# A change to a kernel

A Trainium2 kernel in raw Bass. Each change is traced through the code before it is run; then its result is given, and at the end why.

## The inputs

From the reference program:

~~~python
kernel_name = 'mk_adaln_d2_jaxref_r8_28c836'
~~~

The reference program's inputs, by name, type and shape:

~~~text
L0_attn_x: float32 [8, 256, 128]
L0_attn_w_qkv: float32 [384, 128]
L0_attn_w_gated: float32 [128, 128]
L0_attn_w_proj: float32 [128, 128]
L0_attn_gn_weight: float32 [128]
L0_attn_gn_bias: float32 [128]
L0_ffn_Wg: float32 [128, 8]
L0_ffn_W1: float32 [8, 128, 512]
L0_ffn_b1: float32 [8, 512]
L0_ffn_W2: float32 [8, 512, 128]
L0_ffn_b2: float32 [8, 128]
L0_c: float32 [8, 128]
L0_wmod: float32 [128, 768]
L1_attn_Wq: float32 [128, 128]
L1_attn_Wk: float32 [128, 128]
L1_attn_Wv: float32 [128, 128]
L1_attn_Wo: float32 [128, 128]
L1_ffn_router_w: float32 [8, 128]
L1_ffn_router_b: float32 [8]
L1_ffn_gate_w: float32 [8, 512, 128]
L1_ffn_up_w: float32 [8, 512, 128]
L1_ffn_down_w: float32 [8, 128, 512]
L1_c: float32 [8, 128]
L1_wmod: float32 [128, 768]
~~~

## The kernel

This version passes the check below. Parts that the changes do not touch are left out, as marked.

~~~python
from contextlib import ExitStack
from itertools import zip_longest
import numpy as np
import concourse.bass as bass
from concourse import mybir
F32 = mybir.dt.float32
BF16 = mybir.dt.bfloat16
I32 = mybir.dt.int32
U32 = mybir.dt.uint32
ALU = mybir.AluOpType
ACT = mybir.ActivationFunctionType
AX_X = mybir.AxisListType.X
P = 128
NB, T, C = 8, 256, 128
H, HD = 16, 8
E, F = 8, 512
TOK = NB * T
NT = TOK // P
KT = T // P
FK = F // P
CHOICES = 2
TILES = (CHOICES * TOK + E * (P - 1)) // P
RING = 4
EPS = 1e-5
FLOOR = 0.25
BIG = 3.0e38
PARTS = 3
HALF_ROWS = 64
# ... lines 29 to 35 stand in the diff
TWO_ONES = float(np.array([0x3F803F80], np.uint32).view(np.float32)[0])
CONST_COLS = [("ident", P), ("causal", P), ("same_head", P),
              ("head_avg", P), ("before", P), ("iota", P), ("expert_id", P), ("restart", P),
              ("quad", 4), ("stack_heads", 8), ("steps128", 16), ("trash", TILES), ("tile_id", 32), ("pid1", 1)]
CONST_AT, _o = {}, 0
for _n, _w in CONST_COLS:
    CONST_AT[_n] = (_o, _o + _w)
    _o += _w
CONST_N = _o
D_MAJOR = np.arange(C).reshape(H, HD).T.reshape(-1)
def shape_constants():
    out = np.zeros((P, CONST_N), np.float64)
    rotary = np.zeros((2, P, 2 * T), np.float64)
    def put(name, value):
        a, b = CONST_AT[name]
        out[:, a:b] = value
    p = np.arange(P)
    d, h = p % HD, p // HD
# ... lines 54 to 69 left out
    put("stack_heads", (p % HALF_ROWS - MAX_ROW)[:, None] // 2 == np.arange(HH)[None, :])
# ... lines 71 to 81 left out
LAYER0_TOTAL = {
    **dict.fromkeys(("x_t_ps", "h_t", "v_ps", "x_mid", "out_ps", "w_out", "o_t", "h_mul",
                     "h2_ps", "h2_t", "logits_ps", "logits", "qk_ps", "var", "rstd",
                     "mix3_", "mixed_x", "v_"), NB),
    **dict.fromkeys(("stats", "mv", "xh", "h_tok", "mix1_", "mixed"), 2 * NB),
# ... lines 87 to 92 left out
    "pv_": 4 * NB, "slot_ps": CHOICES * NT, "hot_lane": CHOICES * NT, "hot_vals": 2, "gb_bc": 16,
    **{f"mod_bc{r}": 16 * NB // 4 for r in range(4)},
    "h_stored": 16 * NB // 2, "pair_in": 32 * NB // 2,
# ... lines 96 to 103 left out
        for base in (name[:at], name[:at - 1]):
# ... lines 105 to 114 left out
def at_least(eng, sem, count, base=0):
    if count > 0:
        eng.wait_ge(sem, count + base)
def cnt(b):
    return max(0, min(b + 1, NB))
def adaln_layers(nc, ins, out):
    ctx = ExitStack()
    with ctx:
# ... lines 123 to 127 left out
        sem = Named(lambda name: handle["%s%s" % split_layer(name)[::2]])
        base = Named(lambda name: LAYER0_TOTAL[split_layer(name)[0]] * split_layer(name)[1]
                     if split_layer(name)[0] in LAYER0_TOTAL else 0)
        X = sb("X", [NT, C])
        consts = sb("consts", [CONST_N])
        c_t = sb("c_t", [2, NB])
        sc_t = sb("sc_t", [2, NB])
        mod_pad = sb("mod_pad", [P])
        mod_t = mod_pad[:, 0:2 * 6 * NB].rearrange("p (l k b) -> p l k b", l=2, k=6)
# ... lines 137 to 161 left out
        h_tok = sb("h_tok", [2, KT, C])
# ... lines 163 to 167 left out
        stack_q = sb("stack_q", [STACKS, H * T], BF16)
        stack_k = sb("stack_k", [STACKS, H * T], BF16)
# ... lines 170 to 180 left out
        o_t = sb("o_t", [2, T])
        mod_bc = sb("mod_bc", [4, 3 * C])
        gb_bc = sb("gb_bc", [NB, C])
        w_out = sb("w_out", [2, C])
        row_max = sb("row_max", [KT, H])
        max_parts = sb("max_parts", [2, KT, 2 * H], BF16)
        den_inv = sb("den_inv", [4, 8])
        logits = sb("logits", [E, NT])
# ... lines 189 to 219 left out
        gate_tmp = sb("gate_tmp", [3, 2 * 2, NB])
        neg_mask = sb("neg_mask", [P], BF16)
        def guests(host, host_dt, layout):
            axes = "abcd"[:len(host.shape) - 1]
            flat = host[(slice(None),) * len(host.shape)]
# ... lines 225 to 240 left out
        v_wide = [g for host in (stack_q, stack_k) for g in guests(host[:, STACKS - 2, :], BF16, [([KT, H * 32], F32)] * 2)]
        (mod_w,) = guests(stack_q[:, STACKS - 1, :], BF16, [([2, 6 * C], F32)])
        (sgate,) = guests(stack_q[:, STACKS - 1, :], BF16, [([6, T], F32)])
        (w_now,) = guests(stack_q[:, STACKS - 1, :], BF16, [([2, 2, F], F32)])
        hid_t, hid_g = guests(stack_k[:, STACKS - 1, :], BF16, [([2, F], F32)] * 2)
        rotary, w_qks, w_gate, state, k_tok = guests(
            stack_k[:, STACKS - 1, :], BF16, [([2, 2 * T], F32), ([2 * C], F32), ([C], F32), ([C], F32), ([C], F32)])
        y_mix, y_mix2, y_mix3, max_t = guests(qk, F32, [([KT, C], F32)] * 3 + [([2, T], BF16)])
        (v_y_t,) = guests(y_t, F32, [([KT, 8 * 48], F32)])
        y_keep, v_y_pad, y_tok = guests(y_pad, F32, [([2, 2 * T], F32), ([KT, 8 * 48], F32), ([KT, C], F32)])
        (q_half,) = guests(stack_q[:, 0:2, :], BF16, [([STACKS, HH * T], BF16)])
        (k_half,) = guests(stack_k[:, 0:2, :], BF16, [([STACKS, HH * T], BF16)])
# ... lines 253 to 263 left out
        bank = [ctx.enter_context(nc.psum_tensor(f"bank{i}", [P, 512], F32)) for i in range(4)]
        pair = [ctx.enter_context(nc.psum_tensor(f"pair{i}", [P, 1024], F32)) for i in range(2)]
        P0, P1, P2, Y0 = bank
        HIDDEN = P1[:, :], P2[:, :]
        UP = Y0[:, :], pair[0][:, 0:512]
        Y_ROWS = pair[0][:, 512:512 + C], pair[1][:, 0:C]
        parts_d = dram("parts_d", [2, 2, PARTS, 2, HD, H * T], BF16)
# ... lines 271 to 273 left out
        def const(name):
            a, b = CONST_AT[name]
            return consts[:, a:b]
        block = ctx.enter_context(nc.Block())
        def exp_cells(g):
            s0, t0 = ((0, 0), (0, P), (P, P))[g % 3]
            return [(4 * (g // 3) + n, s0, t0, P) for n in range(4)]
        def is_diagonal(g):
            return g % 3 != 1
        def diagonals(b, g):
            return 8 * b + sum(is_diagonal(i) for i in range(g + 1))
        def half_bank(g):
            return pair[1][:, (g % 2) * 512:(g % 2 + 1) * 512]
        LAG = {0: dict(scores=1, back=2, route=3, last=4, logits=4), 1: dict(max_rows=2, mods=3, back=4, logits=5, last=5)}
        def stages(l, s):
            got = {"front": s, "next": s + 1} | {k: s - v for k, v in LAG[l].items()}
            return {k: (b if 0 <= b < NB else None) for k, b in got.items()}
# ... lines 291 to 297 stand in the diff
        def _(sp):
            xv = ins["x"].rearrange("b (k p) c -> p (b k) c", p=P)
            sp.dma_start(X[:, 0:KT, :], xv[:, 0:KT, :]).then_inc(sem["x_in0"], 16)
            for l in range(2):
                sp.dma_start(mod_w[:, l, :], ins[f"wmod{l}"]).then_inc(sem["mod_in"], 16)
            sp.dma_start(consts[:, :], ins["consts"]).then_inc(sem["consts_in"], 16)
            sp.dma_start(w_qk[:, :], ins["w_qk0"]).then_inc(sem["attn_in"], 16)
            sp.dma_start(w_qks[:, :], ins["w_qks"]).then_inc(sem["attn_in"], 16)
            sp.dma_start(w_v[:, :], ins["w_v0"]).then_inc(sem["attn_in"], 16)
            sp.dma_start(w_gate[:, :], ins["w_gate"]).then_inc(sem["attn_in"], 16)
            sp.dma_start(rotary[:, :, :], ins["rotary"].rearrange("a p t -> p a t")).then_inc(sem["rotary_in"], 16)
            sp.dma_start(X[:, KT:NT, :], xv[:, KT:NT, :]).then_inc(sem["x_in1"], 16)
            sp.dma_start(w_proj[:, :], ins["w_proj0"]).then_inc(sem["late_in"], 16)
            sp.dma_start(gn[:, :], ins["gn"]).then_inc(sem["late_in"], 16)
            sp.dma_start(router_w[:, 0, :], ins["router_w0"]).then_inc(sem["late_in"], 16)
            sp.dma_start(router_w[:, 1, :], ins["router_w1"]).then_inc(sem["late_in"], 16)
            sp.dma_start(router_b[:, :], ins["router_b"].rearrange("(a e) -> a e", a=1).broadcast_to((P, E)))\
              .then_inc(sem["late_in"], 16)
            def store_h(l, b):
                sp.wait_ge(sem[f"h_tok{l}"], base[f"h_tok{l}"] + 2 * (b + 1))
                sp.dma_start(h_d[l][b * T:(b + 1) * T, :].rearrange("(k p) c -> p k c", p=P), h_tok[:, b % 2])\
                  .then_inc(sem[f"h_stored{l}_{b % 2}"], 16)
            def store_parts(l, b):
                sp.wait_ge(sem[f"part3_{l}"], base[f"part3_{l}"] + b + 1)
                d = parts_d[l, b % 2]
                at_least(sp, sem[f"stacked{l}_{b % 2}"], 192 * (b // 2), base[f"stacked{l}_{b % 2}"])
                sp.dma_start(d.rearrange("a s d (h t) -> (d h) (a s) t", t=T),
                             parts[:, b % 2, :, :].rearrange("p a (s t) -> p (a s) t", s=2))\
                  .then_inc(sem[f"parts_out{l}_{b % 2}"], 16)
            def load_stacks(l, b):
                d = parts_d[l, b % 2]
                sp.wait_ge(sem[f"parts_out{l}_{b % 2}"], base[f"parts_out{l}_{b % 2}"] + 16 * (b // 2 + 1))
                at_least(sp, sem["scores_exp"], SLOTS * cnt(b - STACKS))
# ... lines 331 to 337 stand in the diff
                          .then_inc(sem[f"stacked{l}_{b % 2}"], 16)
                        k_src = d[k_part, 1, :, heads]
                        if n > 1:
                            k_src = k_src.unsqueeze(1).broadcast_to((HD, n, HH * T))
# ... lines 342 to 355 stand in the diff
                        sp.wait_ge(sem[f"scattered{r}_{l}"],
                                   base[f"scattered{r}_{l}"] + LAYER0_TOTAL[f"scattered{r}"])
                at_least(sp, sem[f"mixed{l}"], 2 * cnt(b - 2), base[f"mixed{l}"])
                src = ye_d[l][0:CHOICES * TOK, :].rearrange("(a b k p) c -> b p a k c", a=CHOICES, k=KT, p=P)[b]
                for a in range(CHOICES):
                    sp.dma_start(y_pair[:, b % 2, a], src[:, a]).then_inc(sem[f"pair_in{l}_{b % 2}"], 16)
            def mod_of(l, kinds, b):
                rows = mod_d[0:2 * 6 * NB, :].rearrange("(l k b) c -> l k b c", l=2, k=6)
                return rows[l:l + 1, kinds, b, :]
            def load_mod(l, b):
                at_least(sp, sem[f"h_tok{l}"], 2 * cnt(b - 4), base[f"h_tok{l}"])
                if b == 0:
                    sp.wait_ge(sem["mod_stored"], 16)
                    if l == 1:
                        sp.wait_ge(sem["h_tok0"], 2 * NB)
                sp.dma_start(mod_bc[:, b % 4, :].rearrange("p (k c) -> p k c", k=3),
                             mod_of(l, slice(2, 5), b).broadcast_to((P, 3, C))).then_inc(sem[f"mod_bc{b % 4}_{l}"], 16)
            def load_gb(l):
                if l == 1:
                    sp.wait_ge(sem["mix3_0"], NB)
                sp.dma_start(gb_bc[:, :, :], mod_of(l, 5, slice(0, NB)).broadcast_to((P, NB, C))).then_inc(sem[f"gb_bc{l}"], 16)
            sp.wait_ge(sem["mod_rows"], 1)
            sp.dma_start(mod_d, mod_rows[:, :]).then_inc(sem["mod_stored"], 16)
            for s in STEPS[0]:
                b = stages(0, s)
                if b["scores"] is not None:
                    load_mod(0, b["scores"])
                    if b["scores"] == 0:
                        load_gb(0)
                if b["route"] is not None:
                    store_h(0, b["route"])
            sp.wait_ge(sem["v_ps0"], NB)
            sp.dma_start(w_qk[:, :], ins["w_qk1"]).then_inc(sem["w1_in"], 16)
            sp.dma_start(w_v[:, :], ins["w_v1"]).then_inc(sem["w1_in"], 16)
            sp.wait_ge(sem["w_out0"], NB)
            sp.dma_start(w_proj[:, :], ins["w_proj1"]).then_inc(sem["w1_in"], 16)
            for s in STEPS[1]:
                b = stages(1, s)
                if s == -1:
                    load_pair(0, 0)
                    load_pair(0, 1)
                elif s + 2 < NB:
# ... lines 398 to 411 stand in the diff
                sp.wait_ge(sem[f"scattered{r}_1"], base[f"scattered{r}_1"] + LAYER0_TOTAL[f"scattered{r}"])
            n = NT // LAST_LOADS
            src = ye_d[1][0:CHOICES * TOK, :].rearrange("(a h i p) c -> h p a i c", a=CHOICES, h=LAST_LOADS, p=P)
            for h in range(LAST_LOADS):
                for a in range(CHOICES):
                    sp.dma_start(last_pair[:, a, h * n:(h + 1) * n, :], src[h, :, a]).then_inc(sem[f"last_in{h}"], 16)
            for b in range(NB):
                sp.wait_ge(sem["mixed_x1"], base["mixed_x1"] + b + 1)
                sp.dma_start(ov[:, b], X[:, b * KT:(b + 1) * KT, :]).then_inc(sem["stored"], 16)
            sp.wait_ge(sem["stored"], 16 * NB)
        @block.tensor
        def _(pe):
            def transpose_x(l, b):
                pe.wait_ge(sem[f"xh{l}_0"], base[f"xh{l}_0"] + 2 * (b + 1))
                if b == 0 and l == 0:
                    pe.wait_ge(sem["consts_in"], 16)
                for k in range(KT):
# ... lines 429 to 438 left out
            def project_qks(b):
# ... lines 440 to 442 left out
                for side in range(2):
                    i = pe.matmul(P1[:, side * T:(side + 1) * T], w_qks[:, side * C:(side + 1) * C], h_t[:, b % 2],
# ... lines 445 to 453 left out
            def retention_scores(b, g):
# ... lines 455 to 458 left out
                for n in range(2):
                    rows = slice(32 * (2 * (g % 2) + n), 32 * (2 * (g % 2) + n + 1))
                    i = pe.matmul(pair[g % 2][:, n * 512:(n + 1) * 512].rearrange("p (j t) -> p j t", j=4),
                                  qk[rows, b % 3, T + ch * P:T + (ch + 1) * P], q_heads[b % 2][rows, :, ch * P:(ch + 1) * P],
# ... lines 463 to 478 left out
            def keys_to_tokens(b):
# ... lines 480 to 482 left out
                pe.transpose(P1[:, 0:P], qk[:, b % 3, T:T + P], const("ident")).then_inc(sem["k_tok_ps"], 1)
# ... lines 484 to 502 left out
            def project_out(l, b):
                pe.wait_ge(sem[f"o_t{l}"], base[f"o_t{l}"] + b + 1)
                pe.wait_ge(sem[f"w_out{l}"], base[f"w_out{l}"] + b + 1)
                for k in range(KT):
                    i = pe.matmul(P1[:, k * P:(k + 1) * P], o_t[:, b % 2, k * P:(k + 1) * P], w_out[:, b % 2, :],
                                  start=True, stop=True)
                i.then_inc(sem[f"out_ps{l}"], 1)
            def transpose_h2(l, b):
                pe.wait_ge(sem[f"h_tok{l}"], base[f"h_tok{l}"] + 2 * (b + 1))
                for k in range(KT):
                    i = pe.transpose(P0[:, k * P:(k + 1) * P], h_tok[:, b % 2, k], const("ident"))
                i.then_inc(sem[f"h2_ps{l}"], 1)
            def route_logits(l, b):
                pe.wait_ge(sem[f"h2_t{l}"], base[f"h2_t{l}"] + b + 1)
                if b == 0 and l == 0:
                    pe.wait_ge(sem["late_in"], 16 * 5)
                for k in range(KT):
                    i = pe.matmul((P2, P0)[l][:, k * E:(k + 1) * E], h2_t[:, k * P:(k + 1) * P], router_w[:, l, :],
                                  start=True, stop=True)
                i.then_inc(sem[f"logits_ps{l}"], 1)
            pe.wait_ge(sem["mod_in"], 32)
            pe.wait_ge(sem["silu_c"], 1)
            for l in range(2):
                for k in range(6):
                    i = pe.matmul(P2[:, (6 * l + k) * NB:(6 * l + k + 1) * NB], mod_w[:, l, k * C:(k + 1) * C],
                                  sc_t[:, l, :], start=True, stop=True)
            i.then_inc(sem["mod_t_ps"], 1)
            for s in STEPS[0]:
                b = stages(0, s)
                a, m, z, y = b["front"], b["scores"], b["back"], b["route"]
# ... lines 533 to 545 left out
                if s == 0:
                    pe.wait_ge(sem["mod_t"], 8)
                    pe.transpose(P1[:, 0:P], mod_pad[:, :], const("ident")).then_inc(sem["mod_rows_ps"], 1)
# ... lines 549 to 575 left out
                if y is not None:
# ... lines 577 to 582 left out
                    route_logits(0, y)
            def routing(l):
# ... lines 585 to 593 left out
                pe.matmul(P1[:, 0:E], ones_b[:, :], total_b[:, :], start=True, stop=True).then_inc(sem[f"counts_ps{l}"], 1)
# ... lines 595 to 642 left out
            def max_scores(b, g):
# ... lines 644 to 646 left out
                at_least(pe, sem["maxed"], SLOTS * b + g - 1)
                r = b % STACKS
                a, t0, keys, heads = max_cells(g)
                rows = slice(a * HALF_ROWS, a * HALF_ROWS + MAX_ROW)
                for n, h in enumerate(heads):
                    yield pe.matmul(ps[:, n * keys:(n + 1) * keys], q_half[rows, r, h * T + t0:h * T + t0 + P],
                                    k_half[rows, r, h * T:h * T + keys], start=(n == 0), stop=False,
                                    skip_group_check=True)
            def max_mask(b, g):
                _, _, keys, heads = max_cells(g)
                blocks = half[0][g % 2].rearrange("p (n s) -> p n s", n=len(heads))[:, :, keys - P:keys]
                pe.matmul(blocks, ident_b[:, :], neg_mask[:, :].unsqueeze(1).broadcast_to((P, len(heads), P)), start=False,
                          stop=True, skip_group_check=True).then_inc(sem["scores_max"], 1)
            def exp_scores(b, g):
                ps = half[1][g % 2]
                if g == 0:
                    pe.wait_ge(sem[f"max_in{b % 2}"], 32 * (b // 2 + 1))
                at_least(pe, sem["exped"], SLOTS * b + g - 1)
                r = b % STACKS
                for n, (h, s0, t0, cols) in enumerate(exp_cells(g)):
                    rows, at = slice(h // HH * HALF_ROWS, (h // HH + 1) * HALF_ROWS), h % HH * T
                    i = pe.matmul(ps[:, n * cols:(n + 1) * cols], k_half[rows, r, at + s0:at + s0 + P],
                                  q_half[rows, r, at + t0:at + t0 + cols], start=True, stop=True)
                    if n == 3:
                        i.then_inc(sem["scores_exp"], 1)
                    yield i
            def softmax_pv(b, g):
# ... lines 674 to 677 left out
                else:
                    pe.wait_ge(sem["exped"], SLOTS * b + g + 1)
# ... lines 680 to 682 left out
                for n, (h, s0, t0, cols) in enumerate(exp_cells(g)):
                    at = 48 * (4 * a + n) + 16 * j
                    out = 2 * t0 + a * P
                    i = pe.matmul(bank[32 * n:32 * n + 32, out:out + P], v_packed[b % 4][:, s0 // P, at:at + 32],
                                  probs[:, g % 4, n * P:(n + 1) * P], start=(g == 0), stop=(g == SLOTS - 1),
                                  skip_group_check=True)
                i.then_inc(sem["pv_1"], 1)
            def max_to_rows(b):
                pe.wait_ge(sem["max_parts"], 2 * (b + 1))
                for k in range(KT):
                    i = pe.transpose(P0[0:2 * H, k * 64:(k + 1) * 64].bitcast(BF16), max_parts[:, b % 2, k], ident_b[:, :])
                i.then_inc(sem["max_t_ps"], 1)
            def output_by_token(b):
                pe.wait_ge(sem["softmax_y"], b + 1)
                for k in range(4):
                    i = pe.transpose(P1[:, k * P:(k + 1) * P], y_keep[:, b % 2, k * P:(k + 1) * P], const("ident"))
                i.then_inc(sem["y_tok_ps"], 1)
            def output_by_channel(b):
                pe.wait_ge(sem["y_tok"], b + 1)
                for k in range(KT):
                    i = pe.transpose(P1[:, k * P:(k + 1) * P], y_tok[:, k, :], const("ident"))
                i.then_inc(sem["o_t_ps"], 1)
            for s in STEPS[1]:
                b = stages(1, s)
                a, mx, z, y = b["front"], b["max_rows"], b["back"], b["logits"]
                for g in range(SLOTS):
                    w, i = group_at(s, g, EXP_LEAD - 1)
                    m, j = group_at(s, g, MAX_LEAD - 1)
                    for _ in zip_longest(exp_scores(w, i) if w is not None else (), max_scores(m, j) if m is not None else ()):
                        pass
                    if m is not None:
                        max_mask(m, j)
                    w, i = group_at(s, g, EXP_LEAD + 1)
                    if w is not None:
# ... lines 717 to 749 stand in the diff
        def _(ve):
            def norm_stats(l, which, b):
                tag = f"{l}_{which}"
                for k in range(KT):
                    ve.bn_stats(stats[:, which, k], X[:, b * KT + k, :]).then_inc(sem[f"stats{tag}"], 1)
                ve.wait_ge(sem[f"stats{tag}"], base[f"stats{tag}"] + 2 * (b + 1))
                for k in range(KT):
                    ve.bn_aggr(mv[:, which, k], stats[:, which, k]).then_inc(sem[f"mv{tag}"], 1)
                ve.wait_ge(sem[f"mv{tag}"], base[f"mv{tag}"] + 2 * (b + 1))
                ve.tensor_scalar(var_eps[:, which, :], mv[:, which, :, 1], EPS, None, ALU.add).then_inc(sem[f"var{tag}"], 1)
            def norm_apply(l, which, b):
                tag = f"{l}_{which}"
                ve.wait_ge(sem[f"rstd{tag}"], base[f"rstd{tag}"] + b + 1)
                if which == 0:
                    at_least(ve, sem[f"x_t_ps{l}"], cnt(b - 2), base[f"x_t_ps{l}"])
                else:
                    at_least(ve, sem[f"h_mul{l}"], cnt(b - 2), base[f"h_mul{l}"])
# ... lines 767 to 769 left out
            def read_logits(l, b):
                ve.wait_ge(sem[f"logits_ps{l}"], base[f"logits_ps{l}"] + b + 1)
                dst = logits[:, :, b * KT:(b + 1) * KT].rearrange("p e k -> p k e")
                src = (P2, P0)[l][:, 0:KT * E].rearrange("p (k e) -> p k e", e=E)
                if l == 0:
                    ve.tensor_copy(dst, src).then_inc(sem[f"logits{l}"], 1)
                else:
                    ve.tensor_tensor(dst, src, router_b[:, :].unsqueeze(1).broadcast_to((P, KT, E)), ALU.add)\
                      .then_inc(sem[f"logits{l}"], 1)
            def add_to_x(l, b):
                ve.wait_ge(sem[f"out_ps{l}"], base[f"out_ps{l}"] + b + 1)
                xs = X[:, b * KT:(b + 1) * KT, :]
                ve.tensor_tensor(xs, P1[:, 0:T].rearrange("p (k c) -> p k c", k=KT), xs, ALU.add)\
                  .then_inc(sem[f"x_mid{l}"], 1)
            def mask_scores(b, g):
# ... lines 785 to 788 left out
                ve.tensor_tensor(probs[:, 2 * (g % 2):2 * (g % 2) + 2, :].rearrange("p a (n t) -> p (a n) t", t=P),
                                 pair[g % 2][:, :].rearrange("p (n t) -> p n t", t=P),
                                 const("causal").unsqueeze(1).broadcast_to((P, 8, P)), ALU.mult).then_inc(sem["masked"], 1)
# ... lines 792 to 818 left out
            def rotate(b):
# ... lines 820 to 825 left out
                ve.tensor_tensor(rot[:, 1], P1[:, :], rotary[:, 1], ALU.mult).then_inc(sem["rot_b"], 1)
# ... lines 827 to 841 left out
            raw = kinds(P2[:, 0:2 * 6 * NB].rearrange("p (l k b) -> p l k b", l=2, k=6))
# ... lines 843 to 855 left out
            for s in STEPS[0]:
                b = stages(0, s)
                a, m, z, y = b["front"], b["scores"], b["back"], b["route"]
                if b["logits"] is not None:
                    read_logits(0, b["logits"])
# ... lines 861 to 891 left out
            def routing(l):
# ... lines 893 to 898 left out
                over_e = lambda t: t.unsqueeze(1).broadcast_to((P, E, NT))
                L = logits[:, :, :]
                ve.wait_ge(sem[f"logits{l}"], base[f"logits{l}"] + NB)
# ... lines 902 to 923 left out
                done(ve.tensor_tensor(over[:, :, :], P1[:, 0:E].unsqueeze(2).broadcast_to((P, E, 16)),
                                      const("steps128").unsqueeze(1).broadcast_to((P, E, 16)), ALU.is_gt))
# ... lines 926 to 929 left out
                done(ve.scalar_tensor_tensor(out=place[:, :, :], in0=tile_start[:, :].unsqueeze(2).broadcast_to((P, E, NT)),
# ... lines 931 to 942 left out
                i = (ve.tensor_tensor(hot_tile[:, :, :], slot_tile[:, :].unsqueeze(2).broadcast_to((P, CHOICES * NT, TILES)),
                                      iota_b[:, 0:TILES].unsqueeze(1).broadcast_to((P, CHOICES * NT, TILES)),
# ... lines 945 to 949 left out
                for n in range(0, CHOICES * NT, LANES):
                    at_least(ve, sem[f"slot_ps{l}"], n - 3 * LANES, base[f"slot_ps{l}"])
                    ve.tensor_tensor(hot_lane[:, n % (4 * LANES):n % (4 * LANES) + LANES, :],
                                     iota_b[:, :].unsqueeze(1).broadcast_to((P, LANES, P)),
                                     slot_lane[:, n:n + LANES].unsqueeze(2).broadcast_to((P, LANES, P)), ALU.is_equal)\
                      .then_inc(sem[f"hot_lane{l}"], LANES)
                done(ve.tensor_tensor(ended[:, :, :], tile_end[:, :].unsqueeze(1).broadcast_to((P, TILES, E)),
                                      const("iota")[:, 0:TILES].unsqueeze(2).broadcast_to((P, TILES, E)), ALU.is_le))
# ... lines 958 to 1028 left out
            def max_of(b, g):
                ve.wait_ge(sem["scores_max"], SLOTS * b + g + 1)
# ... lines 1031 to 1034 left out
                if i < 2:
                    ve.tensor_reduce(row_max[:, 0, HH * a + 4 * i:HH * a + 4 * i + 4], ps.rearrange("p (h s) -> p h s", h=4),
                                     AX_X, ALU.max).then_inc(sem["maxed"], 1)
                else:
                    at = HH * a + 2 * (i - 2)
                    ve.tensor_reduce(row_max[:, 1, at:at + 2], ps.rearrange("p (h s) -> p h s", h=2), AX_X, ALU.max)\
                      .then_inc(sem["maxed"], 1)
            def split_max(b):
                ve.wait_ge(sem["maxed"], SLOTS * (b + 1))
# ... lines 1044 to 1049 left out
            def rest_of_qk(b):
                ve.wait_ge(sem["part1_1"], base["part1_1"] + b + 1)
                at_least(ve, sem["part3_1"], cnt(b - 2), base["part3_1"])
                ve.tensor_tensor(rest[:, b % 2, :], P0[:, :], parts[:, b % 2, 0, :], ALU.subtract).then_inc(sem["rest1_1"], 1)
            def divide(b):
                ve.wait_ge(sem["y_tok_ps"], b + 1)
                by_head = P1[:, :].rearrange("p (r x) -> p r x", x=16)
                ve.reciprocal(den_inv[:, :, :].rearrange("p k r -> p (k r)"), by_head[:, :, HD]).then_inc(sem["den_inv"], 1)
                ve.wait_ge(sem["den_inv"], b + 1)
                at_least(ve, sem["o_t_ps"], b)
                ve.tensor_tensor(y_tok[:, :, :].rearrange("p k c -> p (k c)").rearrange("p (r x) -> p r x", x=HD), by_head[:, :, 0:HD],
                                 den_inv[:, :, :].rearrange("p k r -> p (k r)").unsqueeze(2).broadcast_to((P, 32, HD)), ALU.mult)\
                  .then_inc(sem["y_tok"], 1)
            for s in STEPS[1]:
                b = stages(1, s)
                a, z, y, n = b["front"], b["back"], b["logits"], b["next"]
                if s == -1:
                    mix(0, 0)
                    mix_into_x(0, 0)
                    ve.wait_ge(sem["mixed_x0"], 1)
                    norm_stats(1, 0, 0)
                    mix(0, 1)
                    norm_apply(1, 0, 0)
                    mix_into_x(0, 1)
                for g in range(SLOTS):
                    m, i = group_at(s, g, MAX_LEAD)
                    if m is not None:
                        max_of(m, i)
                        if i == SLOTS - 1:
                            split_max(m)
                    if g == 0 and n is not None and n > 0:
                        ve.wait_ge(sem["mixed_x0"], n + 1)
# ... lines 1082 to 1103 stand in the diff
                if b < NB:
                    for k in range(KT):
                        i = b * KT + k
                        ve.wait_ge(sem["mix1_1"], base["mix1_1"] + i + 1)
                        ve.scalar_tensor_tensor(out=last_mix2[:, i, :], in0=last_pair[:, 1, i, :], scalar=weight[:, 1, i:i + 1],
                                                in1=last_mix1[:, i, :], op0=ALU.mult, op1=ALU.add).then_inc(sem["mixed1"], 1)
                if b >= 2:
                    xs = slice((b - 2) * KT, (b - 1) * KT)
                    ve.wait_ge(sem["mix3_1"], base["mix3_1"] + b - 1)
                    ve.tensor_tensor(X[:, xs, :], X[:, xs, :], last_mix3[:, xs, :], ALU.add).then_inc(sem["mixed_x1"], 1)
        @block.scalar
        def _(act):
            def modulate(l, b):
                act.wait_ge(sem[f"x_t_ps{l}"], base[f"x_t_ps{l}"] + b + 1)
                at_least(act, sem[f"v_ps{l}"], cnt(b - 2), base[f"v_ps{l}"])
                if b == 0 and l == 0:
                    act.wait_ge(sem["mod_t"], 8)
                act.activation(h_t[:, b % 2], P0[:, 0:T], ACT.Identity, bias=mod_t[:, l, 0, b:b + 1],
# ... lines 1122 to 1128 left out
            def first_part(l, b):
                at_least(act, sem[f"parts_out{l}_{b % 2}"], 16 * (b // 2), base[f"parts_out{l}_{b % 2}"])
                act.wait_ge(sem["qk_ps1"], base["qk_ps1"] + b + 1)
                act.copy(parts[:, b % 2, 0, :], P0[:, :]).then_inc(sem["part1_1"], 1)
            def second_part(l, b):
                act.wait_ge(sem[f"rest1_{l}"], base[f"rest1_{l}"] + b + 1)
                act.copy(parts[:, b % 2, 1, :], rest[:, b % 2, :]).then_inc(sem[f"part2_{l}"], 1)
            def keep_h2(l, b):
                act.wait_ge(sem[f"h2_ps{l}"], base[f"h2_ps{l}"] + b + 1)
                at_least(act, sem[f"logits_ps{l}"], b, base[f"logits_ps{l}"])
                act.copy(h2_t[:, :], P0[:, 0:T]).then_inc(sem[f"h2_t{l}"], 1)
# ... lines 1140 to 1151 left out
            for s in STEPS[0]:
                b = stages(0, s)
                a, m, z, y = b["front"], b["scores"], b["back"], b["route"]
                if a is not None:
                    modulate(0, a)
                if s == 0:
                    act.wait_ge(sem["mod_rows_ps"], 1)
                    act.copy(mod_rows[:, :], P1[:, 0:P]).then_inc(sem["mod_rows"], 1)
                if m is not None:
                    act.wait_ge(sem["k_tok_ps"], m + 1)
                    at_least(act, sem["state_ps"], m)
                    act.copy(k_tok[:, :], P1[:, 0:P]).then_inc(sem["k_tok"], 1)
                if z is not None:
                    act.wait_ge(sem["gn_avg_ps"], z + 1)
                    at_least(act, sem["gn_b"], z)
                    act.copy(gn_avg[:, :], P2[:, 0:2]).then_inc(sem["gn_avg"], 1)
                if a is not None:
# ... lines 1169 to 1172 left out
                    for k in range(KT):
                        to = v_wide[a % 4][:, k, :].rearrange("p (q x) -> p q x", q=4)
                        for j in range(4):
                            i = act.copy(to[:, :, 40 * j:40 * j + HD],
# ... lines 1177 to 1181 left out
                if m is not None:
                    act.wait_ge(sem["y_ps0_done"], m + 1)
                    at_least(act, sem["y_n"], cnt(m - 3))
                    act.copy(y_t[:, m % 3, :], Y0[:, 0:T]).then_inc(sem["y_kept"], 1)
                if y is not None:
                    keep_h2(0, y)
                if 0 <= s < STACKS:
                    act.copy(k_half[:, s, :].rearrange("p (h t) -> p h t", h=HH),
                             const("stack_heads").unsqueeze(2).broadcast_to((P, HH, T))).then_inc(sem["stack_heads"], 1)
                if a is not None:
                    load_expert(0, a)
            def expert_tiles(l):
                def keep_x_t(n, r):
                    act.wait_ge(sem[f"x_t_e_ps{l}"], base[f"x_t_e_ps{l}"] + n + 1)
                    act.copy(x_t[:, r % 2, :], P0[:, 0:P]).then_inc(sem[f"x_t{l}"], 1)
                def copy_first(n, r, e):
                    if l == 0:
                        act.copy(b_now[:, r, :], B1[:, bass.ds(e, 1), :].rearrange("p e k -> p (e k)")).then_inc(sem["w_now0"], 1)
                        act.copy(w_now[:, r % 2, 0, :], W1[:, bass.ds(e, 1), :].rearrange("p e f -> p (e f)"))\
                           .then_inc(sem["w_now0"], 1)
                    else:
                        act.copy(w_now[:, r % 2, 0, :], W1[:, bass.ds(e, 1), :].rearrange("p e f -> p (e f)"))\
                           .then_inc(sem["w_now1"], 1)
                        act.copy(w_now[:, r % 2, 1, :], W_up[:, bass.ds(e, 1), :].rearrange("p e f -> p (e f)"))\
# ... lines 1206 to 1245 left out
            act.wait_ge(sem["scores0"], 4 * NB)
            b2 = ins["b2"].rearrange("(a e) c -> a (e c)", a=1)
            act.dma_start(B2[:, :, :].rearrange("p e c -> p (e c)"), b2.broadcast_to((P, E * C))).then_inc(sem["experts0_in"], 16)
            gap_exp_of(0)
            expert_tiles(0)
            act.wait_ge(sem["y_ps0"], TILES)
            act.wait_ge(sem["w_now0"], 2 * TILES)
            act.wait_ge(sem["w2_now0"], 2 * TILES)
            for s in STEPS[1]:
                b = stages(1, s)
                a, z, mx, y = b["front"], b["back"], b["max_rows"], b["logits"]
                def keep_v():
                    act.wait_ge(sem["v_ps1"], base["v_ps1"] + a + 1)
                    if a == 0:
                        act.wait_ge(sem["v_ones"], 8)
                    at_least(act, sem["pv_1"], SLOTS * cnt(a - 4), base["pv_1"])
                    to = v_packed[a % 4].rearrange("p k (q x) -> p (k q) x", q=8)
                    got = P1[:, 0:T].rearrange("p (k a j n d) -> p (k a) n j d", k=KT, a=2, j=2, n=4)
# ... lines 1264 to 1269 stand in the diff
                if 0 <= s - 1 < E:
                    load_expert(1, s - 1)
                for g in range(SLOTS):
                    w, i = group_at(s, g, EXP_LEAD)
                    if w is not None:
                        act.wait_ge(sem["scores_exp"], SLOTS * w + i + 1)
                        at_least(act, sem["pv_1"], SLOTS * w + i - 3, base["pv_1"])
                        act.activation(probs[:, i % 4, :], half_bank(i), ACT.Exp, scale=float(HD) ** -0.5)\
# ... lines 1278 to 1305 stand in the diff
            for i in range(NT):
                if i % (NT // LAST_LOADS) == 0:
                    act.wait_ge(sem[f"last_in{i // (NT // LAST_LOADS)}"], 32)
                act.activation(last_mix1[:, i, :], last_pair[:, 0, i, :], ACT.Copy, scale=weight[:, 0, i:i + 1])\
                   .then_inc(sem["mix1_1"], 1)
        @block.gpsimd
        def _(gp):
            def inverse_root(l, which, b):
                gp.wait_ge(sem[f"var{l}_{which}"], base[f"var{l}_{which}"] + b + 1)
                gp.tensor_tensor(rstd[:, which, :], var_eps[:, which, :], half_neg[:, :], ALU.pow)\
                  .then_inc(sem[f"rstd{l}_{which}"], 1)
            def modulate_rows(l, b):
                gp.wait_ge(sem[f"xh{l}_1"], base[f"xh{l}_1"] + 2 * (b + 1))
                gp.wait_ge(sem[f"mod_bc{b % 4}_{l}"], base[f"mod_bc{b % 4}_{l}"] + 16 * (b // 4 + 1))
                wide = lambda k: mod_bc[:, b % 4, k * C:(k + 1) * C].unsqueeze(1).broadcast_to((P, KT, C))
                at_least(gp, sem[f"h_stored{l}_{b % 2}"], 16 * (b // 2), base[f"h_stored{l}_{b % 2}"])
                at_least(gp, sem[f"h2_ps{l}"], cnt(b - 2), base[f"h2_ps{l}"])
# ... lines 1323 to 1343 left out
            for dst, name in ((before_b, "before"), (iota_b, "iota"), (ident_b, "ident"), (tile_id_b, "tile_id")):
# ... lines 1345 to 1349 left out
            for s in STEPS[0]:
                b = stages(0, s)
                a, m, z, y, n = b["front"], b["scores"], b["back"], b["route"], b["next"]
# ... lines 1353 to 1361 left out
                if z is not None:
# ... lines 1363 to 1365 left out
                    gp.tensor_tensor(o_t[:, z % 2, :], y_n[:, :], sgate[:, z % 6, :], ALU.mult).then_inc(sem["o_t0"], 1)
# ... lines 1367 to 1372 left out
            def expert_tiles(l):
# ... lines 1374 to 1384 left out
                gp.tensor_tensor(hot_vals[:, :, 1, :], hot_tile[:, :, :],
                                 tile_id_b[:, :].unsqueeze(2).broadcast_to((P, CHOICES * NT, TILES)), ALU.mult)\
                  .then_inc(sem[f"hot_vals{l}"], 1)
                gp.wait_ge(sem[f"src_row{l}"], base[f"src_row{l}"] + 1)
                for r in range(2):
                    gp.wait_ge(sem[f"h_stored{l}_{r}"], base[f"h_stored{l}_{r}"] + 16 * (NB // 2))
# ... lines 1391 to 1397 left out
            def mix3(l, b):
# ... lines 1399 to 1402 left out
                gp.tensor_tensor(y_mix3[:, :, :], y_mix2[:, :, :], gb_bc[:, b, :].unsqueeze(1).broadcast_to((P, KT, C)),
# ... lines 1404 to 1409 left out
                gp.memset(v_packed[r].rearrange("p k (q x) -> p (k q) x", q=8)[:, :, 16:32], 0.0).then_inc(sem["v_ones"], 1)
            for s in STEPS[1]:
                b = stages(1, s)
                a, z, n = b["front"], b["back"], b["next"]
                if s == -1:
                    mix3(0, 0)
                    inverse_root(1, 0, 0)
                    mix3(0, 1)
                for g in range(SLOTS):
                    w, i = group_at(s, g, EXP_LEAD)
                    if w is not None and is_diagonal(i):
                        gp.wait_ge(sem["exped"], SLOTS * w + i + 1)
                        cells = probs[:, i % 4, :].rearrange("p (n t) -> p n t", t=P)
                        gp.affine_select(out=cells, in_=cells, compare_op=ALU.is_ge, fill=0.0, base=0,
                                         pattern=[[0, 4], [1, P]], channel_multiplier=-1)\
                          .then_inc(sem["probs_causal"], 1)
                    if g == 1 and n is not None and n > 0:
# ... lines 1427 to 1437 stand in the diff
            expert_tiles(1)
            gp.wait_ge(sem["gb_bc1"], base["gb_bc1"] + 16)
            for b in range(NB):
                rows = slice(b * KT, (b + 1) * KT)
                gp.wait_ge(sem["mixed1"], base["mixed1"] + 2 * (b + 1))
                gp.tensor_tensor(last_mix3[:, rows, :], last_mix2[:, rows, :],
                                 gb_bc[:, b, :].unsqueeze(1).broadcast_to((P, KT, C)), ALU.mult).then_inc(sem["mix3_1"], 1)
def kernel(**inputs):
    import concourse.bacc as bacc
    from concourse.bass_utils import run_bass_kernel_spmd
    a = {k: np.asarray(v) for k, v in inputs.items()}
    pair_swap = np.arange(C) ^ 1
    w_qkv = a["L0_attn_w_qkv"]
    q_w, k_w, v_w = w_qkv[0:C], w_qkv[C:2 * C], w_qkv[2 * C:]
    order = D_MAJOR
    consts, rotary = shape_constants()
    arrays = {
# ... lines 1455 to 1478 left out
    out = nc.dram_tensor("out_x", (NB, T, C), F32, kind="ExternalOutput").ap()
# ... lines 1480 to 1482 left out
~~~

## The check

Each version is built for the chip and then run in the instruction-level simulator with its race detector on. The run must end, and the outputs must be finite and agree with the reference within bounds. A version can fail by a data race, a semaphore race, a deadlock, NaN or inf, wrong values, a read of memory that it has not written, or a refusal by the build. The simulator fills memory that was never written with NaN and refuses most reads of bytes that still belong to an earlier tile.

## Change 1, to the kernel above

~~~diff
--- before.py
+++ after.py
@@ -29,7 +29,7 @@
 MAX_ROW = 48
 HH = H // 2
 SLOTS = 12
-MAX_LATE = 4
+MAX_LATE = 6
 LAST_LOADS = 4
 LANES = 4
 STACKS = 4
@@ -291,7 +291,7 @@
         def group_at(s, g, lead):
             k = SLOTS * s + g - lead
             return divmod(k, SLOTS) if 0 <= k < NB * SLOTS else (None, None)
-        EXP_LEAD = SLOTS * LAG[1]["mods"]
+        EXP_LEAD = SLOTS * LAG[1]["mods"] + 1
         MAX_LEAD = SLOTS + MAX_LATE
         STEPS = {l: range(-1, NB + LAG[l]["last"]) for l in range(2)}
         @block.sync
@@ -331,7 +331,7 @@
                 if b == 0:
                     sp.wait_ge(sem["stack_heads"], STACKS)
                 r = b % STACKS
-                for a in range(2):
+                for a in (1, 0):
                     row, heads = a * HALF_ROWS, slice(a * HH * T, (a + 1) * HH * T)
                     for k_part, n in ((0, 3), (1, 2), (2, 1)):
                         sp.dma_start(q_half[row:row + n * HD, r, :], d[0:n, 0, :, heads].rearrange("n d f -> d n f"))\
@@ -342,14 +342,6 @@
                         sp.dma_start(k_half[row:row + n * HD, r, :], k_src)\
                           .then_inc(sem[f"stacked{l}_{b % 2}"], 16)
                         row += n * HD
-            def stack_max(b):
-                sp.wait_ge(sem["max_t"], b + 1)
-                at_least(sp, sem["scores_exp"], SLOTS * cnt(b - STACKS))
-                for a in range(2):
-                    rows = slice(a * HALF_ROWS + MAX_ROW, (a + 1) * HALF_ROWS)
-                    sp.dma_start(q_half[rows, b % STACKS, :].rearrange("p (h t) -> p h t", h=HH),
-                                 max_t[a * H:(a + 1) * H, b % 2, :].unsqueeze(1).broadcast_to((H, HH, T)))\
-                      .then_inc(sem[f"max_in{b % 2}"], 16)
             def load_pair(l, b):
                 if b == 0:
                     for r in range(RING):
@@ -398,14 +390,11 @@
                     load_pair(0, s + 2)
                 if b["mods"] is not None:
                     load_mod(1, b["mods"])
+                if b["logits"] is not None:
+                    store_h(1, b["logits"])
                 if b["front"] is not None:
                     store_parts(1, b["front"])
-                if b["max_rows"] is not None:
-                    stack_max(b["max_rows"])
-                if b["front"] is not None:
                     load_stacks(1, b["front"])
-                if b["logits"] is not None:
-                    store_h(1, b["logits"])
             load_gb(1)
             ov = out.rearrange("b (k p) c -> p b k c", p=P)
             for r in range(RING):
@@ -717,33 +706,33 @@
                         softmax_pv(w, i)
                     if g == 0 and a is not None:
                         at_least(pe, sem["max_t"], cnt(s - 3))
+                        at_least(pe, sem["logits1"], cnt(s - 6), base["logits1"])
                         transpose_x(1, a)
-                    if g == 1 and y is not None:
-                        at_least(pe, sem["h_t1"], cnt(s), base["h_t1"])
-                        at_least(pe, sem["max_t"], cnt(s - 3))
-                        transpose_h2(1, y)
-                    if g == 2 and a is not None:
-                        at_least(pe, sem["h2_t1"], cnt(s - 5), base["h2_t1"])
+                    if g == 1 and a is not None:
                         project_qk(1, a)
-                    if g == 2 and z is not None:
+                    if g == 3 and z is not None:
                         at_least(pe, sem["v_1"], cnt(s - 1), base["v_1"])
                         output_by_token(z)
-                    if g == 5 and z is not None:
+                    if g == 6 and z is not None:
                         output_by_channel(z)
-                    if g == 5 and y is not None:
-                        at_least(pe, sem["part1_1"], cnt(s), base["part1_1"])
-                        at_least(pe, sem["rest1_1"], cnt(s), base["rest1_1"])
-                        route_logits(1, y)
                     if g == 7 and mx is not None:
                         at_least(pe, sem["part1_1"], cnt(s), base["part1_1"])
                         at_least(pe, sem["rest1_1"], cnt(s), base["rest1_1"])
-                        at_least(pe, sem["logits1"], cnt(s - 5), base["logits1"])
+                        at_least(pe, sem["logits1"], cnt(s - 6), base["logits1"])
                         max_to_rows(mx)
-                    if g == 7 and z is not None:
+                    if g == 8 and y is not None:
+                        at_least(pe, sem["part1_1"], cnt(s), base["part1_1"])
+                        at_least(pe, sem["rest1_1"], cnt(s), base["rest1_1"])
+                        at_least(pe, sem["max_t"], cnt(s - 2))
+                        at_least(pe, sem["logits1"], cnt(s - 6), base["logits1"])
+                        transpose_h2(1, y)
+                    if g == 8 and z is not None:
                         project_out(1, z)
-                    if g == 9 and a is not None:
+                    if g == 10 and a is not None:
                         at_least(pe, sem["x_mid1"], cnt(s - 4), base["x_mid1"])
                         project_v(1, a, P1)
+                    if g == 10 and y is not None:
+                        route_logits(1, y)
             routing(1)
             expert_tiles(1)
         @block.vector
@@ -1082,22 +1071,22 @@
                         norm_stats(1, 0, n)
                     if g == 2 and a is not None:
                         rest_of_qk(a)
-                    if g == 3 and z is not None:
+                    if g == 4 and z is not None:
                         divide(z)
-                    if g == 5 and y is not None:
-                        read_logits(1, y)
-                    if g == 4 and n is not None and n > 0:
+                    if g == 5 and n is not None and n > 0:
                         norm_apply(1, 0, n)
-                    if g == 6 and 0 <= s and s + 2 < NB:
+                    if g == 7 and 0 <= s and s + 2 < NB:
                         mix(0, s + 2)
-                    if g == 8 and z is not None:
+                    if g == 9 and z is not None:
                         add_to_x(1, z)
                         ve.wait_ge(sem["x_mid1"], base["x_mid1"] + z + 1)
                         norm_stats(1, 1, z)
-                    if g == 9 and 0 <= s and s + 2 < NB:
+                    if g == 10 and 0 <= s and s + 2 < NB:
                         mix_into_x(0, s + 2)
-                    if g == 10 and z is not None:
+                    if g == 11 and z is not None:
                         norm_apply(1, 1, z)
+                    if g == 11 and y is not None:
+                        read_logits(1, y)
             routing(1)
             expert_tiles(1)
             for b in range(NB + 2):
@@ -1264,6 +1253,14 @@
                     for j in range(2):
                         i = act.copy(to[:, :, 32 * j:32 * j + HD].rearrange("p (m n) d -> p m n d", n=4), got[:, :, :, j])
                     i.then_inc(sem["v_1"], 1)
+                def stack_max(b):
+                    act.wait_ge(sem["max_t"], b + 1)
+                    at_least(act, sem["scores_exp"], SLOTS * cnt(b - STACKS))
+                    for a in range(2):
+                        rows = slice(a * HALF_ROWS + MAX_ROW, (a + 1) * HALF_ROWS)
+                        act.dma_start(q_half[rows, b % STACKS, :].rearrange("p (h t) -> p h t", h=HH),
+                                     max_t[a * H:(a + 1) * H, b % 2, :].unsqueeze(1).broadcast_to((H, HH, T)))\
+                          .then_inc(sem[f"max_in{b % 2}"], 16)
                 if s == -1:
                     mix1(0, 0)
                     mix1(0, 1)
@@ -1278,28 +1275,30 @@
                            .then_inc(sem["exped"], 1)
                     if g == 0 and a is not None:
                         modulate(1, a)
-                    if g == 1 and z is not None:
+                    if g == 2 and a is not None:
+                        first_part(1, a)
+                    if g == 2 and z is not None:
                         act.wait_ge(sem["pv_1"], base["pv_1"] + SLOTS * (z + 1))
                         at_least(act, sem["y_tok_ps"], cnt(z - 2))
                         act.copy(y_keep[:, z % 2, :], (Y0, P2)[z % 2][:, :]).then_inc(sem["softmax_y"], 1)
-                    if g == 2 and a is not None:
-                        first_part(1, a)
-                    if g == 4 and a is not None:
+                    if g == 3 and a is not None:
                         second_part(1, a)
                     if g == 5 and 0 <= s and s + 2 < NB:
                         mix1(0, s + 2)
-                    if g == 6 and z is not None:
-                        act.wait_ge(sem["o_t_ps"], z + 1)
-                        at_least(act, sem["out_ps1"], cnt(z - 2), base["out_ps1"])
-                        act.copy(o_t[:, z % 2, :], P1[:, 0:T]).then_inc(sem["o_t1"], 1)
                     if g == 7 and mx is not None:
                         act.wait_ge(sem["max_t_ps"], mx + 1)
                         at_least(act, sem[f"max_in{mx % 2}"], 32 * (mx // 2))
                         act.copy(max_t[0:2 * H, mx % 2, :], P0[0:2 * H, 0:P].bitcast(BF16)).then_inc(sem["max_t"], 1)
-                    if g == 9 and a is not None:
+                    if g == 7 and z is not None:
+                        act.wait_ge(sem["o_t_ps"], z + 1)
+                        at_least(act, sem["out_ps1"], cnt(z - 2), base["out_ps1"])
+                        act.copy(o_t[:, z % 2, :], P1[:, 0:T]).then_inc(sem["o_t1"], 1)
+                    if g == 8 and mx is not None:
+                        stack_max(mx)
+                    if g == 9 and y is not None:
+                        keep_h2(1, y)
+                    if g == 10 and a is not None:
                         keep_v()
-                    if g == 1 and y is not None:
-                        keep_h2(1, y)
             gap_exp_of(1)
             expert_tiles(1)
             act.wait_ge(sem["weights1"], base["weights1"] + 1)
@@ -1427,11 +1426,11 @@
                         inverse_root(1, 0, n)
                     if g == 2 and z is not None:
                         scale_w_out(1, z)
-                    if g == 5 and a is not None:
+                    if g == 4 and a is not None:
                         third_part(1, a)
                     if g == 7 and 0 <= s and s + 2 < NB:
                         mix3(0, s + 2)
-                    if g == 8 and z is not None:
+                    if g == 9 and z is not None:
                         inverse_root(1, 1, z)
                     if g == 11 and z is not None:
                         modulate_rows(1, z)
~~~

### Trace

1. Hunks in order.
 - MAX_LATE goes 4 to 6, so MAX_LEAD becomes 18. EXP_LEAD becomes 12*3+1 = 37.
 - load_stacks takes a in (1, 0): q_half and k_half rows, semaphore stacked.
 - stack_max leaves the SP queue. SP now issues store_h(1) before store_parts and load_stacks.
 - PE layer-1 slots: transpose_x g0 with a logits1 wait, project_qk g1, output_by_token g3, output_by_channel g6, max_to_rows g7, transpose_h2 and project_out g8, project_v and route_logits g10. Banks P0 and P1.
 - VectorE: divide g4, norm_apply g5 and g11, mix g7, add_to_x g9, mix_into_x g10, read_logits g11.
 - ScalarE: stack_max as its own DMA at g8; first_part and y_keep g2, second_part g3, max_t and o_t g7, keep_h2 g9, keep_v g10.
 - GpSimd: third_part g4, inverse_root(1,1) g9.

2. Exp pipeline with lead 37. At step s, PE scores index 12s+g-36, ScalarE exponentiates 12s+g-37, and PE runs pv on 12s+g-38. At s=4, g=0, the three are (1,0), (0,11), (0,10); at g=1 pv takes (0,11). The ScalarE copy of image z=0 sits at g2 and waits `SLOTS * (z + 1)` = 12 above base, which PE reaches at g1. Last index 95: score at s=10 g11, exp at s=11 g0, pv at s=11 g1. z=7 falls at s=11, inside range(-1,13). No group is dropped.

3. Max pipeline with lead 18. At step s, g0, VectorE takes (s-2,6); (s-2,11) and split_max fall at g5, and (s-1,0) at g6. max_to_rows(s-2) at g7 waits max_parts 2(b+1), already produced. Last: PE scores 95 at s=9 g4, VectorE at s=9 g5, and mx=7 at s=9 g7. stack_max(7) runs at g8, and exp_scores(7,0) at s=10 g0 waits max_in1 = 32*4 = 128. Counts agree.

4. Can PE and the readers wait in a cycle? PE score k waits exped k-1, whose last member ScalarE handles at slot g-1 as its first work. The maxed wait likewise points to VectorE's first work of slot g-1. Chain through one step: x_t g0, modulate g0, qk_ps g1, part1 g2, rest1 g2, part2 g3, GpSimd third_part g4. Second chain: softmax_y g2, PE g3, divide g4, PE g6, o_t g7, project_out g8, add_to_x g9, inverse_root g9, norm_apply g11. Third: max_t_ps g7, max_t g7, h2_ps g8, h2_t g9, logits_ps g10, read_logits g11. Each wait points to an earlier slot, or to the same slot where the producer precedes it. No cycle.

5. Does SP now block by putting store_h first? At step s it waits h_tok for y=s-5, written by modulate_rows in step s-1 at g11. That row needs h_stored of s-7, h2_ps of s-7 and mod_bc of s-5, all issued before. Nothing in step s is required, so store_parts(s) follows. load_stacks waits scores_exp of image s-4, finished by PE in step s-1 g11. The SP queue cannot stall itself.

6. P0 reuse. Writers in order: transpose_x(s), project_qk(s), max_to_rows(s-2), transpose_h2(s-5), route_logits(s-5).
 - transpose_x: max_t cnt(s-3) covers the max copy of s-3, and logits1 cnt(s-6) covers the VectorE read of s-6. At s=8, a is None.
 - project_qk: the removed h2_t1 wait guarded a transpose that now comes later. The remaining reader is modulate, whose h_t is project_qk's own operand; its wait line is left out and unchanged.
 - max_to_rows: part1_1 and rest1_1 cnt(s) cover both qk readers; logits1 cnt(s-6) covers steps 8 and 9 as well.
 - transpose_h2: part1, rest1, max_t cnt(s-2), logits cnt(s-6). At s=12 these are 8, 8, 8, 7; image 6 was read in step 11.
 - route_logits: h2_t y+1 means keep_h2 has finished reading P0, so dropping its former part1 and rest1 waits leaves nothing open.

7. Early trip where max_to_rows does not exist: can transpose_x(1) overwrite P0 while rest_of_qk(0) reads? transpose_x waits xh1_0 for image 1, written by norm_apply at step 0 g5 on VectorE, after rest_of_qk at g2 on the same queue. The skill page on PSUM calls the VectorE queue strict FIFO. rest_of_qk waited part1, so the ScalarE read is done as well. Closed by `pe.wait_ge(sem[f"xh{l}_0"], ...)`.

8. P1. output_by_token waits v_1 cnt(s-1), covering keep_v of step s-1. output_by_channel waits y_tok, whose operation reads P1 after den_inv. project_out waits o_t, and project_v waits x_mid cnt(s-4). For s below 4 only project_v uses P1; keep_v(0) precedes modulate(1) on ScalarE, and projection of image 1 depends on that modulate. Closed.

9. Y0 and P2. The copy of z uses parity z%2, while pv(z+1) starts at g2 on the other bank. pv(z+2) starts a step later; its guard is among omitted lines, which the diff does not alter. The relative one-slot shift applies to both copy and pv. keep_v(s) reuses v_packed[s%4] after pv of s-4, waited explicitly and complete at g1.

10. stack_max on ScalarE. It waits max_t b+1 before the DMA reads max_t, so the engine's own copy has completed. The destination rows 48..63 and 112..127 are disjoint from load_stacks rows 0..47 and 64..111 (3*8+2*8+8=48). The old occupant, image b-4, is covered by scores_exp. For mx=2, the copy into max_t slot 0 first waits max_in0 = 32, both DMAs of image 0. Hence increments of images 0 and 2 never mix below PE's threshold. The skill page on DMA permits issue from ACT, with no cast (BF16 both sides). The two-DMA total is 32, as waited.

11. load_stacks order. The row base comes from a, so reversing changes no address; twelve DMAs still sum to 192. The PE wait on stacked lies in omitted lines and cannot be checked for partial thresholds.

12. Remaining moves. o_t[z%2] waits out_ps1 cnt(z-2); h2_t waits logits_ps b. The mix order is act g5, VectorE g7, GpSimd g7, VectorE g10, and next step's norm_stats waits mixed_x0 n+1. The issue order on the row buffers is unchanged: split_max at g5 precedes max_of(s-1,0) at g6, as it did with the smaller lead.

13. Forecast: every P0 and P1 handoff has a wait covering its new neighbour. The riskiest new access is transpose_h2 at g8 writing P0 just after the max copy; `at_least(pe, sem["max_t"], cnt(s - 2))` closes it. Residual risk lies in the omitted waits of max_scores and softmax_pv. A pass is expected.

Verdict before the run: it passes the check (chance of passing: 86 in 100).

### Result

The version passed the check. It also gave the right result on a Trainium2 chip.

## Why change 1 passed

A near version failed with a data race:

~~~text
PsumBankConflict: PSUM bank conflict (core 0): PE WRITE(bank0) and the earlier DVE READ(bank0) both use PSUM bank 0, partitions 0-31, and nothing orders them: the earlier instruction is DVE instruction #796 and engine PE is only synchronized with DVE instructions through #795.
Prior Instruction I-6996 : DVE TensorTensor wait:S[logits_ps]>=15 out=[dt.float32@logits_set+12:[[128, 128], [1, 2], [16, 8]]] in=[dt.float32@bank0_set:[[512, 128], [1, 16]], dt.float32@router_b_set:[[8, 128], [0, 2], [1, 8]]] op=AluOpType.add  update:S[logits]++1
[cut]
~~~

From that version to this one:

~~~diff
--- before.py
+++ after.py
@@ -725,4 +725,5 @@
                         at_least(pe, sem["rest1_1"], cnt(s), base["rest1_1"])
                         at_least(pe, sem["max_t"], cnt(s - 2))
+                        at_least(pe, sem["logits1"], cnt(s - 6), base["logits1"])
                         transpose_h2(1, y)
                     if g == 8 and z is not None:
~~~

The easiest place to break is bank P0 in the drain of layer 1. Change 1 moves `read_logits(1, y)` to the last VectorE slot, g 11, after `norm_apply(1, 1, z)`. At s = 11 it reads image 6. At s = 12, `a`, `mx` and `z` are all None, so `transpose_h2(1, 7)` is the first PE write to P0 since that read was issued. Its own wait, on `h_tok1`, goes back through `modulate_rows` to `norm_apply(1, 1, 7)`, which VectorE issues just before the read. It therefore does not cover the read.

The near version's message shows this. `logits_ps` >= 15 is base 8 plus 7, and output offset 12 is 6 * KT: the read of image 6. PE is synchronized only through #795, likely the last `norm_apply` instruction, and the read is #796. The PE writer is not printed; it is likely `transpose_h2(1, 7)`. The added `at_least(pe, sem["logits1"], cnt(s - 6), base["logits1"])` requires 8 + 7 = 15 at s = 12 and orders the pair.

At s = 10 and 11 the `y_tok` wait in `output_by_channel` already covers the previous read, since `divide` follows it on VectorE. Up to s = 9, `transpose_x` or `max_to_rows` carries the `logits1` wait.

The rule is that two engines on one bank and quadrant need an ordering. It comes from the message and the Trainium skill's PSUM page.

The trace in hindsight. The forecast was right. Step 6 decided it: for `transpose_h2` at s = 12 it counted the waits as 8, 8, 8 and 7, and the 7 is the one whose absence failed the near version. Step 13 picked the `max_t` wait as the line that closes the riskiest access. The near version kept that wait and still failed, so the `logits1` wait beside it was the one to name.

Steps 6 (the wait of `project_qk` on the output of `modulate`), 9 (the guard of `softmax_pv`) and 11 (the PE wait on `stacked`) rested in part on left-out lines. The simulator pass settles those doubts for the checker. The chip gave the right result, though one right result does not prove that every ordering holds.

To carry over. When a PSUM read moves behind other work on its engine, check the next write to that bank in the drain steps too, where the stages that carried the ordering waits no longer run; a wait on the read's predecessor does not cover the read.
